# A change to a kernel

A Trainium2 kernel in raw Bass. Each change is traced through the code before it is run; then its result is given, and at the end why.

## The inputs

From the reference program:

~~~python
kernel_name = 'mk_adj_ffn_d1_adj_r2_ca9358'
_drawn_inputs = setup_inputs
def setup_inputs(seed: int=0):
    np.random.seed(seed)
    _w = jnp.asarray
    def _rec_inputs():
        import jax
        import jax.numpy as jnp
        _gk = jax.random.key(seed)
        x = -0.0002928 + 1 * jax.random.normal(jax.random.fold_in(_gk, 1), (64, 128, 128), jnp.float32)
        _w = (1.0 + jnp.arange(128, dtype=jnp.float32)) ** (-0.5)
        _w = _w / _w.mean()
        _pij = jnp.clip(0.015625 * _w[:, None] * _w[None, :], 0.0, 1.0)
        _a = jax.random.uniform(jax.random.fold_in(_gk, 2), (64, 128, 128)) < _pij
        _af = _a.astype(jnp.float32)
        adj = _af
        return (x, adj)
    x, adj = _rec_inputs()
    def _L0_gnn_setup():
        import jax, jax.numpy as jnp
        import numpy as np
        ALPHA = 0.2
        NEG = -9000000000000000.0
        key = jax.random.key(seed)
        k1, k2, k3, k4 = jax.random.split(key, 4)
        B, N, F_in, F_out = (8, 1024, 128, 128)
        x = jax.random.normal(k1, (B, N, F_in), dtype=jnp.float32)
        adj = (jax.random.uniform(k2, (B, N, N)) < 0.05).astype(jnp.float32)
        W = jax.random.normal(k3, (F_in, F_out), jnp.float32) * (1.414 * np.sqrt(2.0 / (F_in + F_out)))
        a = jax.random.normal(k4, (2 * F_out, 1), jnp.float32) * (1.414 * np.sqrt(2.0 / (2 * F_out + 1)))
        return {'input': x, 'adj': adj, 'W': W, 'a': a}
    _L0_gnn_all = _L0_gnn_setup()
    _L0_gnn_in = {k: v for k, v in _L0_gnn_all.items() if k in ('W', 'a')}
    del _L0_gnn_all
    def _L0_ffn_setup():
        import jax, jax.numpy as jnp
        import numpy as np
        TOP_K = 2
        key = jax.random.key(seed)
        ks = jax.random.split(key, 4)
        B, L, D, H, E = (8, 2048, 128, 512, 8)
        s = 0.02
        return {'x': jax.random.normal(ks[0], (B, L, D), jnp.float32), 'Wg': jax.random.normal(ks[1], (D, E), jnp.float32) * s, 'bg': jnp.zeros((E,), jnp.float32), 'W1': jax.random.normal(ks[2], (E, D, H), jnp.float32) * s, 'b1': jnp.zeros((E, H), jnp.float32), 'W2': jax.random.normal(ks[3], (E, H, D), jnp.float32) * s, 'b2': jnp.zeros((E, D), jnp.float32)}
    _L0_ffn_all = _L0_ffn_setup()
    _L0_ffn_in = {k: v for k, v in _L0_ffn_all.items() if k in ('Wg', 'bg', 'W1', 'b1', 'W2', 'b2')}
    del _L0_ffn_all
    return {'x': x, 'adj': adj, 'L0_gnn_W': _L0_gnn_in['W'], 'L0_gnn_a': _L0_gnn_in['a'], 'L0_ffn_Wg': _L0_ffn_in['Wg'], 'L0_ffn_bg': _L0_ffn_in['bg'], 'L0_ffn_W1': _L0_ffn_in['W1'], 'L0_ffn_b1': _L0_ffn_in['b1'], 'L0_ffn_W2': _L0_ffn_in['W2'], 'L0_ffn_b2': _L0_ffn_in['b2']}
def setup_inputs(seed=0):
    import zlib
    import numpy as np
    out = dict(_drawn_inputs(seed))
    spreads = {'L0_ffn_bg': (0.0, 0.1), 'L0_ffn_b1': (0.0, 0.595), 'L0_ffn_b2': (0.0, 0.1)}
    factors = {}
    for name, (base, spread) in spreads.items():
        noise = np.random.default_rng([zlib.crc32(name.encode()), seed]).standard_normal(out[name].shape)
        drawn = base * np.exp(spread * noise) if base else spread * noise
        out[name] = jnp.asarray(drawn.astype(out[name].dtype))
    for name, factor in factors.items():
        out[name] = (out[name] * factor).astype(out[name].dtype)
    return out
~~~

## The kernel

This version passes the check below. Parts that the changes do not touch are left out, as marked.

~~~python
from contextlib import ExitStack
import concourse.bass as bass
from concourse import mybir
ALU = mybir.AluOpType
ACT = mybir.ActivationFunctionType
AX = mybir.AxisListType
F32 = mybir.dt.float32
F32R = mybir.dt.float32r
I32 = mybir.dt.int32
P = 128
ALPHA = 0.2
NEG = -9000000000000000.0
EPS = 1e-5
LOW = -3.0e38
def gat_moe(nc, x, adj, W, a, Wg, bg, W1, b1, W2, b2, out):
    B, N, D = x.shape
    E, _, H = W1.shape
    T = B * N
    G = 4
# ... lines 20 to 33 stand in the diff
    with ExitStack() as ctx:
        def sb(name, shape, dt=F32):
# ... lines 36 to 45 stand in the diff
        lower = sb("lower", [P, P])
        w_gat_s = sb("w_gat_s", [P, D + 1])
        w_gat = w_gat_s[:, 0:D]
        w_gatT = sb("w_gatT", [D, P])
        a_both = sb("a_both", [D, 2])
        a_sum = sb("a_sum", [D, 1])
# ... lines 52 to 60 left out
        mask = sb("mask", [P, 2, G, N])
        xn = sb("xn", [P, 2, G, D])
        RING = 3
        adj_ring = sb("adj_ring", [P, RING, G, N])
        xnT = sb("xnT", [P, G, N])
        h_sb = sb("h_sb", [P, 2, G, D + 1])
        attT = sb("attT", [P, G, N])
        att = sb("att", [P, G, N])
        exp_u = sb("exp_u", [P, G, D])
        xe = sb("xe", [P, G, D])
        xn2T = sb("xn2T", [P, G, N])
        act_h = sb("act_h", [P, 2, C, QUAD])
        WR = 2
        w_raw = sb("w_raw", [P, WR, H])
        w_parts = sb("w_parts", [P, WR, 2, H], F32R)
        xT_hi = sb("xT_hi", [P, 2, QUAD], F32R)
        xT_lo = sb("xT_lo", [P, 2, QUAD], F32R)
        stats = sb("stats", [P, G, 6])
        stats2 = sb("stats2", [P, G, 6])
        mv = sb("mv", [P, 2, 2, G, 2])
        log_var = sb("log_var", [P, 2, G])
        guess = sb("guess", [P, 2, G])
        newton = sb("newton", [P, 2, 2, G])
# ... lines 84 to 86 left out
        edges = sb("edges", [P, 2, 2, G])
        alone = sb("alone", [P, 2, 2, G])
        leaky = sb("leaky", [P, G])
        shift = sb("shift", [P, 2, G])
        expo = sb("expo", [P, 2, G])
# ... lines 92 to 137 stand in the diff
        DESTS = 8
        dest = sb("dest", [P, DESTS, TILES], I32)
        yT = sb("yT", [P, 2, QUAD])
        YS = 4
        y_sb = sb("y_sb", [P, YS, TILES, D])
        XS = 8
        x_in = [sem(f"x_in{i}") for i in range(XS)]
        adj_in = [sem(f"adj_in{i}") for i in range(RING)]
        const_in, bias_in = sem("const_in"), sem("bias_in")
        w_in = [sem(f"w_in{i}") for i in range(WR)]
        w_out = [sem(f"w_out{i}") for i in range(WR)]
        w1_here = [sem(f"w1_here{i}") for i in range(WS)]
# ... lines 150 to 156 stand in the diff
        stats_made, mv_made, stats2_made, mv2_made = sem("stats_made"), sem("mv_made"), sem("stats2_made"), sem("mv2_made")
        log_made, guess_made, newton_step, back_made = sem("log_made"), sem("guess_made"), sem("newton_step"), sem("back_made")
        normed, normed2 = sem("normed"), sem("normed2")
        xT_done, xT_copied = sem("xT_done"), sem("xT_copied")
        h_done, h_copied = sem("h_done"), sem("h_copied")
        mask_made, counted = sem("mask_made"), sem("counted")
        soft_step, soft_exp, att_done = sem("soft_step"), sem("soft_exp"), sem("att_done")
        aT_done, aT_copied = sem("aT_done"), sem("aT_copied")
# ... lines 165 to 174 stand in the diff
        gT_done, gT_high, gT_low = sem("gT_done"), sem("gT_high"), sem("gT_low")
        pre_done, gelu_done, out_done = sem("pre_done"), sem("gelu_done"), sem("out_done")
        yT_copied, y_done, y_copied = sem("yT_copied"), sem("y_done"), sem("y_copied")
        scattered = [sem(f"scattered{i}") for i in range(YS)]
        y_rows_in = [[sem(f"y{k}_in{i}") for i in range(AHEAD)] for k in range(K)]
        y1_gated, first_added, both_added = sem("y1_gated"), sem("first_added"), sem("both_added")
# ... lines 181 to 187 stand in the diff
        def flat(ap):
            return ap.rearrange("p g d -> p (g d)")
        def some(t, j):
            return t[:, j * G:(j + 1) * G, :]
        def norms(t):
            lo = 0 if 0 <= t < NB else 1
            hi = 2 if 0 <= t - 3 < NB else 1
            return (lo, hi) if lo < hi else None
        def group_ending(j):
            return next((n for n, (_, end) in enumerate(GROUPS) if end == j + 1), None)
        def used(slot):
            return len(range(slot, NB, SLOTS))
# ... lines 200 to 203 left out
        def _(sp):
# ... lines 205 to 209 left out
            for t in range(NB):
# ... lines 211 to 215 left out
                if 0 <= e < E:
                    wait(sp, w_low, e - WR + 1)
                    sp.dma_start(w_raw[:, e % WR], W1[e]).then_inc(w_in[e % WR], 16)
                e = t - 5
                if 0 <= e < E:
                    sp.wait_ge(w_low, e + 1)
                    sp.dma_start(w_dram[e], w_parts[:, e % WR].bitcast(F32)).then_inc(w_out[e % WR], 16)
# ... lines 223 to 257 stand in the diff
                             w_dram[bass.ds(whose, 1)].rearrange("o p k h -> (o p) (k h)")).then_inc(w1_here[i % WS], 16)
                wait(sp, out_done, (i - WS + 1) * C)
                sp.dma_start(w2_now[:, i % WS].rearrange("p (c d) -> p c d", d=D),
                             W2[bass.ds(whose, 1)].rearrange("o (c p) d -> p (o c) d", p=P)).then_inc(w2_here[i % WS], 16)
            for s in range(YS):
# ... lines 263 to 269 stand in the diff
                sp.wait_ge(both_added, j + 1)
                if j + AHEAD < NB:
                    fetch(j + AHEAD)
                wait(sp, out_sent[j % AHEAD], j // AHEAD * 16)
                sp.dma_start(out_dram[j], some(x_all, j)).then_inc(out_sent[j % AHEAD], 16)
            for r in range(AHEAD):
                sp.wait_ge(out_sent[r], 16 * NB // AHEAD)
        @block.gpsimd
        def _(pool):
            pool.memset(ident[:], 0.0).then_inc(made, 1)
            pool.wait_ge(made, 1)
            pool.affine_select(out=ident[:], in_=ident[:], compare_op=ALU.not_equal, fill=1.0, base=0,
# ... lines 282 to 336 stand in the diff
                    pool.indirect_dma_start(
                        y_dram, bass.IndirectOffsetOnAxis(ap=dest[:, i % DESTS, t:t + 1], axis=0),
                        y_sb[:, i % YS, t, :], None).then_inc(scattered[i % YS], 16)
            for j in range(NB):
                pool.wait_ge(first_added, j + 1)
                pool.wait_ge(y1_gated, j + 1)
                pool.tensor_tensor(some(x_all, j), some(x_all, j), y_in[1][:, j % AHEAD], ALU.add).then_inc(both_added, 1)
        @block.scalar
        def _(act):
# ... lines 346 to 354 left out
            for t in range(STEPS):
# ... lines 356 to 370 left out
                if has(1):
# ... lines 372 to 374 left out
                    for g in range(G):
                        last = act.activation(xn[:, j % 2, g, :], x_all[:, j * G + g, :], ACT.Identity,
                                              bias=back[:, j % 2, 0, g:g + 1], scale=rstd[:, j % 2, 0, g:g + 1])
                    last.then_inc(normed, 1)
                if has(3):
                    j = t - 3
                    act.wait_ge(u_done, j + 1)
                    wait(act, elu_made, j)
                    act.activation(flat(exp_u), bank[5 + j % 2][:], ACT.Exp).then_inc(u_exp, 1)
                if has(1):
                    j = t - 1
                    act.wait_ge(xT_done, j + 1)
                    wait(act, h_done, j)
                    act.activation(flat(xnT), bank[0][:], ACT.Copy).then_inc(xT_copied, 1)
# ... lines 389 to 395 stand in the diff
                    last.then_inc(normed2, 1)
                if has(2):
                    j = t - 2
                    act.wait_ge(aT_done, j + 1)
                    wait(act, u_done, j)
                    act.activation(flat(attT), bank[1][:], ACT.Copy).then_inc(aT_copied, 1)
                if has(1):
# ... lines 403 to 406 left out
                    for b in range(2):
                        last = act.activation(h_sb[:, j % 2, 2 * b:2 * b + 2, :], bank[3 + b][:, 0:2 * (D + 1)].rearrange(
# ... lines 409 to 423 left out
            regs = [act.alloc_register(f"bias_of{i}") for i in range(8)]
# ... lines 425 to 441 left out
            for j in range(NB):
                act.wait_ge(y_rows_in[1][j % AHEAD], j // AHEAD * 16 + 16)
                for g in range(G):
                    last = act.activation(y_in[1][:, j % AHEAD, g, :], y_in[1][:, j % AHEAD, g, :], ACT.Copy,
# ... lines 446 to 448 left out
        def _(dve):
# ... lines 450 to 453 left out
            def link(instruction):
                done[0] += 1
                instruction.then_inc(route, 1)
                dve.wait_ge(route, done[0])
            def choose(n):
                start, end = GROUPS[n]
                m = (end - start) * G
                graphs = slice(start * G, end * G)
# ... lines 462 to 501 stand in the diff
                dve.tensor_scalar(pay[:, s:s + end - start, :, SECOND], key[:, 1, 0:m].rearrange("p (s g) -> p s g", g=G),
                                  -1.0, float(E), ALU.mult, ALU.add).then_inc(placed, 1)
            newton_steps = 0
            for t in range(STEPS):
                def has(k):
                    return 0 <= t - k < NB
                j0, j2, j3, j5 = t, t - 2, t - 3, t - 5
# ... lines 509 to 576 left out
                if has(2):
# ... lines 578 to 581 left out
                    dve.tensor_tensor(att_a[:], w[4], w[3], ALU.mult).then_inc(soft_step, 1)
                if has(2):
                    dve.wait_ge(soft_step, j2 * SOFT + SOFT)
                    wait(dve, aT_done, j2)
                    for g in range(G):
                        last = dve.tensor_scalar(att[:, g, :], mask[:, e2, g, :], att_a[:, g:g + 1], att_b[:, g:g + 1],
                                                 ALU.mult, ALU.add)
                    last.then_inc(att_done, 1)
                if has(5):
# ... lines 591 to 596 stand in the diff
                                             ).then_inc(elu_made, 1)
                if has(0):
                    dve.wait_ge(adj_in[j0 % RING], j0 // RING * 16 + 16)
                    wait(dve, att_done, j0 - 1)
                    dve.tensor_scalar(mask[:, j0 % 2], adj_ring[:, j0 % RING], 0.0, None, ALU.is_gt).then_inc(mask_made, 1)
                if has(3):
                    dve.wait_ge(elu_made, j3 + 1)
                    dve.scalar_tensor_tensor(flat(some(x_all, j3)), bank[5 + j3 % 2][:], 0.0, flat(xe), ALU.max, ALU.add
# ... lines 605 to 608 left out
                if has(3):
                    dve.wait_ge(x2_done, j3 + 1)
                    for g in range(G):
                        last = dve.bn_stats(stats2[:, g, :], x_all[:, j3 * G + g, :])
# ... lines 613 to 617 left out
                if has(3):
                    dve.wait_ge(stats2_made, j3 + 1)
                    for g in range(G):
                        last = dve.bn_aggr(mv[:, t % 2, 1, g, :], stats2[:, g, :])
                    last.then_inc(mv2_made, 1)
                if has(0):
                    dve.wait_ge(counted, 2 * j0 + 2)
                    dve.tensor_scalar(alone[:, j0 % 2], edges[:, j0 % 2, ::-1, :], 0.0, None, ALU.is_equal)
                n = group_ending(j5)
# ... lines 627 to 648 stand in the diff
            link(dve.reciprocal(gate[:, 0, :], gate[:, 1, :]))
            dve.tensor_tensor(gate[:, 1, :], gap[:], gate[:, 0, :], ALU.mult).then_inc(gates_made, 1)
            regs = [dve.alloc_register(f"bias2_of{i}") for i in range(8)]
            def turned_low(q):
                dve.wait_ge(gT_high, q + 1)
                wait(dve, pre_done, (q - 1) * C)
                dve.tensor_tensor(xT_lo[:, q % 2], bank[0][:], xT_hi[:, q % 2].bitcast(F32), ALU.subtract).then_inc(gT_low, 1)
# ... lines 656 to 662 stand in the diff
                dve.tensor_tensor(dest[:, q % DESTS], which[:, q % 2], xg[:, s, :, TOKEN], ALU.add).then_inc(dest_made, 1)
            find_dest(0)
            turned_low(0)
            for i in range(NQ + 2):
                if i % 4 == 0 and i < NQ:
                    dve.load(regs[i % 8:i % 8 + 4], expert_i[0:1, i:i + 4])
                q = i - 2
                if q >= 0:
                    of_expert = dve.snap(regs[q % 8], min_val=0, max_val=E - 1)
                    dve.wait_ge(out_done, (q + 1) * C)
                    wait(dve, y_done, q - 1)
                    dve.tensor_scalar(yT[:, q % 2], bank[5 + q % 2][:], b2_cols[:, bass.ds(of_expert, 1)], None, ALU.add
                                      ).then_inc(yT_copied, 1)
# ... lines 676 to 681 stand in the diff
                    dve.tensor_copy(flat(y_sb[:, q % YS]), bank[7][:]).then_inc(y_copied, 1)
            for j in range(NB):
                dve.wait_ge(y_rows_in[0][j % AHEAD], j // AHEAD * 16 + 16)
                for g in range(G):
                    last = dve.scalar_tensor_tensor(x_all[:, j * G + g, :], y_in[0][:, j % AHEAD, g, :],
                                                    gate[:, 0, j * G + g:j * G + g + 1], x_all[:, j * G + g, :],
                                                    ALU.mult, ALU.add)
                last.then_inc(first_added, 1)
        @block.tensor
        def _(pe):
# ... lines 692 to 700 left out
            for t in range(STEPS):
                def has(k):
                    return 0 <= t - k < NB
                if has(5):
                    j = t - 5
                    pe.wait_ge(x2T_copied, j + 1)
                    for g in range(G):
                        last = pe.matmul(bank[2][:, g * E:(g + 1) * E], xn2T[:, g, :], w_gate[:], start=True, stop=True)
                    last.then_inc(logit_done, 1)
                if has(1):
# ... lines 711 to 713 left out
                    for g in range(G):
                        last = pe.transpose(bank[0][:, g * N:(g + 1) * N], xn[:, j % 2, g, :], ident[:])
                    last.then_inc(xT_done, 1)
                if has(2):
# ... lines 718 to 720 left out
                    for g in range(G):
                        last = pe.transpose(bank[1][:, g * N:(g + 1) * N], att[:, g, :], ident[:])
                    last.then_inc(aT_done, 1)
                if has(1):
# ... lines 725 to 727 left out
                    for g in range(G):
                        last = pe.matmul(bank[3 + g // 2][:, g % 2 * (D + 1):(g % 2 + 1) * (D + 1)], xnT[:, g, :], w_gat_s[:],
                                         start=True, stop=True)
                    last.then_inc(h_done, 1)
                if has(4):
# ... lines 733 to 735 left out
                    for g in range(G):
                        last = pe.transpose(bank[2][:, g * N:(g + 1) * N], pay[:, j % SLOTS, g, 0:D], ident[:])
                    last.then_inc(x2T_done, 1)
                if has(2):
# ... lines 740 to 742 left out
                    wait(pe, x2_done, j - 1)
                    for g in range(G):
                        last = pe.matmul(bank[5 + j % 2][:, g * D:(g + 1) * D], attT[:, g, :], h_sb[:, j % 2, g, 0:D],
                                         start=True, stop=True)
                    last.then_inc(u_done, 1)
                n = group_ending(t - 5)
                if n is not None:
                    m = (GROUPS[n][1] - GROUPS[n][0]) * G
# ... lines 751 to 761 stand in the diff
                wait(pe, gT_low, q)
                for t in range(TILES):
                    last = pe.transpose(bank[0][:, t * P:(t + 1) * P], xg[:, q % LOADS, t, 0:D], ident[:])
                last.then_inc(gT_done, 1)
            def up(q, c):
                wait(pe, gelu_done, (q - 1) * C + c + 1)
                hidden = slice(c * P, (c + 1) * P)
# ... lines 769 to 780 left out
            def back_turn(q):
                pe.wait_ge(yT_copied, q + 1)
                wait(pe, y_copied, q)
                for t in range(TILES):
                    last = pe.transpose(bank[7][:, t * P:(t + 1) * P], yT[:, q % 2, t * P:(t + 1) * P], ident[:])
# ... lines 786 to 800 left out
def kernel(**inputs):
# ... lines 802 to 811 left out
    shape = inputs['x'].shape
# ... lines 813 to 816 left out
~~~

## The check

Each version is built for the chip and then run in the instruction-level simulator with its race detector on. The run must end, and the outputs must be finite and agree with the reference within bounds. A version can fail by a data race, a semaphore race, a deadlock, NaN or inf, wrong values, a read of memory that it has not written, or a refusal by the build. The simulator fills memory that was never written with NaN and refuses most reads of bytes that still belong to an earlier tile. The race detector takes semaphore waits and drains, with what follows from them, as order. Queue order serves between TensorE's matmuls and transposes, except in the row-tile case below; on another engine it does not order a compute instruction's write after an earlier compute instruction's read, whatever the distance. It also counts as data races, when nothing orders them, two engines on one PSUM bank and 32-partition quadrant, reads included; two matmuls from different row tiles of one tiling mode into one bank and quadrant; and two Pool instructions in which different Q7 cores both read or both write the same 16 partitions, the cores being counted from each operand's start partition. A wait on an engine's compute instruction covers its earlier compute instructions. Most reads of SBUF or PSUM bytes last written under another tensor's name are refused, padding included.

## Change 1, to the kernel above

~~~diff
--- before.py
+++ after.py
@@ -20,14 +20,24 @@
     NB = B // G
     C = H // P
     K = 2
-    TILES = 4
-    QUAD = TILES * P
-    NQ = K * T // QUAD + E - 1
-    REGION = T + QUAD
-    SPARE = E - 1
+    TILES = RUN = 4
+    QUAD = RUN * P
+    PAIRS = E * (E - 1) // 2
+    GROUPS = [(0, 4), (4, 8), (8, 12), (12, 14), (14, 16)]
+    NG = len(GROUPS)
+    GROUP_ROWS = [(end - start) * G * N + PAIRS * (RUN - 1) for start, end in GROUPS]
+    GROUP_START = [sum(GROUP_ROWS[:n]) for n in range(NG)]
+    SORTED = sum(GROUP_ROWS)
+    NQ = (K * SORTED + E * (QUAD - RUN)) // QUAD
+    SPARE = NQ - K * T // QUAD + 1
+    SEGS = NG * E + 1
+    BLANKS = 4
+    EXTRA = -(-(SORTED + SPARE * QUAD) // (BLANKS * P)) * BLANKS * P
+    LANES = EXTRA // (BLANKS * P)
     ROW = D + 2
     TOKEN, SECOND = D, D + 1
     assert N == P and D == P and NB % 2 == 0 and H % P == 0 and E * C + E <= P
+    assert GROUPS[-1][1] == NB and all(rows % RUN == 0 for rows in GROUP_ROWS)
     x_dram = x.rearrange("(b g) n d -> b n g d", g=G)
     adj_dram = adj.rearrange("(b g) n d -> b n g d", g=G)
     out_dram = out.rearrange("(b g) n d -> b n g d", g=G)
@@ -36,10 +46,11 @@
             return ctx.enter_context(nc.sbuf_tensor(name, shape, dt))
         def sem(name):
             return ctx.enter_context(nc.semaphore(name))
-        rows_dram = nc.dram_tensor("rows_dram", (E * REGION + SPARE * QUAD, ROW), F32, kind="Internal").ap()
+        rows_dram = nc.dram_tensor("rows_dram", (EXTRA, ROW), F32, kind="Internal").ap()
         w_dram = nc.dram_tensor("w_dram", (E, P, 2, H), F32, kind="Internal").ap()
-        y_dram = nc.dram_tensor("y_dram", (K * T + (E + E) * QUAD, D), F32, kind="Internal").ap()
-        y_load = y_dram[0:K * T, :].rearrange("(k b g n) d -> b k n g d", k=K, g=G, n=N)
+        run_rows = rows_dram.rearrange("(r t) c -> r (t c)", t=RUN)
+        y_dram = nc.dram_tensor("y_dram", (K * (T + EXTRA), D), F32, kind="Internal").ap()
+        y_load = [y_dram[k * (T + EXTRA):k * (T + EXTRA) + T, :].rearrange("(b g n) d -> b n g d", g=G, n=N) for k in range(K)]
         bank = [ctx.enter_context(nc.psum_tensor(f"bank{i}", [P, 512], F32)) for i in range(8)]
         ident = sb("ident", [P, P])
         ones = sb("ones", [P, P])
@@ -92,46 +103,64 @@
         weigh = sb("weigh", [P, 5, G])
         att_a = sb("att_a", [P, G])
         att_b = sb("att_b", [P, G])
-        SLOTS = 6
+        SLOTS = 8
         pay = sb("pay", [P, SLOTS, G, ROW])
         logits = sb("logits", [P, B, E])
-        MOST = 2 * G
+        MOST = 4 * G
         rev = sb("rev", [P, E])
         rev_i = sb("rev_i", [P, E], I32)
         work = sb("work", [P, 2, MOST, E])
         first = sb("first", [P, K, MOST])
         key = sb("key", [P, K, MOST])
-        chosen = sb("chosen", [P, K, MOST, E])
-        member = sb("member", [P, E, MOST + 1])
-        upto = sb("upto", [P, E, MOST + 1])
-        reset = sb("reset", [P, E, MOST + 1])
-        seat = sb("seat", [P, MOST, E])
-        picked = sb("picked", [P, K, MOST, E])
-        row = sb("row", [P, K, MOST])
-        row_i = sb("row_i", [P, K, B], I32)
-        base_i = sb("base_i", [P, E], I32)
-        base = sb("base", [P, E])
+        chosen = sb("chosen", [P, MOST, E])
+        low_key = sb("low_key", [P, 2, MOST])
+        code = sb("code", [P, MOST])
+        codes = sb("codes", [P, PAIRS])
+        codes_i = sb("codes_i", [P, PAIRS], I32)
+        member_s = sb("member", [P, PAIRS * (MOST + 1)])
+        upto_s = sb("upto", [P, PAIRS * (MOST + 1)])
+        reset_s = sb("reset", [P, 2, PAIRS * (MOST + 1)])
+        picked_s = sb("picked", [P, 2, PAIRS * MOST])
+        row = sb("row", [P, MOST])
+        runs_i = sb("runs_i", [P, 2, PAIRS], I32)
+        runs_end = sb("runs_end", [P, PAIRS])
+        runs = sb("runs", [P, 2, PAIRS, 2])
+        offset = sb("offset", [P, PAIRS])
+        def per_pair(t, m):
+            return t[:, 0:PAIRS * (m + 1)].rearrange("p (b g) -> p b g", g=m + 1)
+        row_i = sb("row_i", [P, B], I32)
         token_i = sb("token_i", [P, B], I32)
         token = sb("token", [P, B])
         gap = sb("gap", [P, B])
         gate = sb("gate", [P, K, B])
-        pad_i = sb("pad_i", [P, E, TILES], I32)
-        y_buf = sb("y_buf", [P, E * TILES * ROW])
-        pad = y_buf[:].rearrange("p (e t c) -> p e t c", e=E, t=TILES)
+        assert LANES * ROW <= 2 * C * QUAD
+        blank = act_h[:].rearrange("p i c q -> p (i c q)")[:, 0:LANES * ROW].rearrange("p (t c) -> p t c", c=ROW)
+        blank_i = sb("blank_i", [P, LANES], I32)
         AHEAD = 4
+        y_buf = sb("y_buf", [P, K * AHEAD * G * D])
         y_in = [y_buf[:, k * AHEAD * G * D:(k + 1) * AHEAD * G * D].rearrange("p (a g d) -> p a g d", a=AHEAD, g=G)
                 for k in range(K)]
         NR = -(-NQ // 4) * 4
         quad_i = sb("quad_i", [P, NR], I32)
         quad = sb("quad", [P, NR])
-        quads = sb("quads", [P, 4, E])
+        place_i = sb("place_i", [P, NR], I32)
+        place_f = sb("place_f", [P, NR])
+        seg = sb("seg", [P, E, SEGS, 2])
+        seg_len, seg_run = (seg[:, :, :, k].rearrange("p e s -> p (e s)") for k in range(2))
+        seg_end = sb("seg_end", [P, E * SEGS])
+        always = sb("always", [P, E * SEGS])
+        seg_shift = sb("seg_shift", [P, E * SEGS])
+        seg_step = sb("seg_step", [P, E * SEGS])
+        quads = sb("quads", [P, 3, E])
         quads_i = sb("quads_i", [P, 2, E], I32)
-        past = sb("past", [P, 2, E, NR])
+        MANY = 4
+        PIECES = [(q, min(q + MANY, NQ)) for q in range(0, NQ, MANY)]
+        past = sb("past", [P, MANY, E * SEGS - 1])
+        past_expert = sb("past_expert", [P, NR, E - 1])
+        run_f = sb("run_f", [P, NR])
+        run_i = sb("run_i", [P, NR], I32)
         expert = sb("expert", [P, NR])
         expert_i = sb("expert_i", [P, NR], I32)
-        start_f = sb("start_f", [P, NR])
-        start_i = sb("start_i", [P, NR], I32)
-        pad_row = sb("pad_row", [P, E], I32)
         LOADS = 3
         xg = sb("xg", [P, LOADS, TILES, ROW])
         which = sb("which", [P, 2, TILES])
@@ -150,7 +179,7 @@
         w2_here = [sem(f"w2_here{i}") for i in range(WS)]
         made, ident_made, tables_made, bias_done, bias_copied = (
             sem("made"), sem("ident_made"), sem("tables_made"), sem("bias_done"), sem("bias_copied"))
-        pad_step, spare_out, pad_made, pads_out = sem("pad_step"), sem("spare_out"), sem("pad_made"), sem("pads_out")
+        blank_step, blank_out = sem("blank_step"), sem("blank_out")
         a_summed, wT_done, wT_copied, ws_done, ws_copied = (
             sem("a_summed"), sem("wT_done"), sem("wT_copied"), sem("ws_done"), sem("ws_copied"))
         w_high, w_low = sem("w_high"), sem("w_low")
@@ -165,10 +194,10 @@
         u_done, u_exp, elu_made, x2_done = sem("u_done"), sem("u_exp"), sem("elu_made"), sem("x2_done")
         x2T_done, x2T_copied = sem("x2T_done"), sem("x2T_copied")
         logit_done, logit_copied = sem("logit_done"), sem("logit_copied")
-        route, scanned, seated, placed = sem("route"), sem("scanned"), sem("seated"), sem("placed")
+        route, scanned, seated, runs_made, placed = sem("route"), sem("scanned"), sem("seated"), sem("runs_made"), sem("placed")
         token_set = sem("token_set")
         sent = [sem(f"sent{i}") for i in range(SLOTS)]
-        counts, experts_known = sem("counts"), sem("experts_known")
+        pairs_spread, experts_known, runs_known = sem("pairs_spread"), sem("experts_known"), sem("runs_known")
         gap_exp, gates_made = sem("gap_exp"), sem("gates_made")
         xg_in = [sem(f"xg_in{i}") for i in range(LOADS)]
         dest_step, dest_made = sem("dest_step"), sem("dest_made")
@@ -181,7 +210,6 @@
         out_sent = [sem(f"out_sent{i}") for i in range(AHEAD)]
         HEAD, SOFT = 3, 10
         STEPS = NB + 6
-        GROUPS = [(j, j + 2) for j in range(0, NB - 2, 2)] + [(NB - 2, NB - 1), (NB - 1, NB)]
         def wait(eng, semaphore, value):
             if value > 0:
                 eng.wait_ge(semaphore, value)
@@ -223,35 +251,13 @@
                 if t == 0:
                     sp.dma_start(b_rows[0:E * C, :], b1.rearrange("e (c p) -> (e c) p", p=P)).then_inc(bias_in, 16)
                     sp.dma_start(b_rows[E * C:E * C + E, :], b2).then_inc(bias_in, 16)
-                if t == 2:
-                    sp.wait_ge(pad_step, 3)
-                    sp.dma_start(rows_dram[E * REGION:E * REGION + SPARE * QUAD, :].rearrange("(e p t) c -> p e (t c)", p=P, t=TILES),
-                                 pad[:, 0:SPARE].rearrange("p e t c -> p e (t c)")).then_inc(spare_out, 16)
-            sp.wait_ge(pad_made, 1)
             sp.wait_ge(experts_known, 1)
-            regs = [sp.alloc_register(f"row_at{i}") for i in range(8)]
             of_expert = [sp.alloc_register(f"weights_of{i}") for i in range(4)]
-            sp.load(regs[0:8], pad_row[0:1, 0:8])
-            for e in range(E):
-                at = sp.snap(regs[e], min_val=0, max_val=E * REGION - QUAD)
-                sp.dma_start(rows_dram[bass.ds(at, QUAD), :].rearrange("(p t) c -> p (t c)", t=TILES),
-                             pad[:, e].rearrange("p t c -> p (t c)")).then_inc(pads_out, 16)
-            for s in range(SLOTS):
-                sp.wait_ge(sent[s], 16 * K * G * used(s))
-            sp.wait_ge(pads_out, 16 * E)
-            sp.wait_ge(spare_out, 16)
             for r in range(WR):
                 sp.wait_ge(w_out[r], 16 * E // WR)
             for i in range(NQ):
                 if i % 4 == 0:
-                    sp.load(regs[i % 8:i % 8 + 4], start_i[0:1, i:i + 4])
                     sp.load(of_expert[0:4], expert_i[0:1, i:i + 4])
-                s = i % LOADS
-                wait(sp, gT_done, i - LOADS + 1)
-                wait(sp, dest_made, i - LOADS + 1)
-                at = sp.snap(regs[i % 8], min_val=0, max_val=E * REGION + (SPARE - 1) * QUAD)
-                sp.dma_start(xg[:, s].rearrange("p t c -> p (t c)"),
-                             rows_dram[bass.ds(at, QUAD), :].rearrange("(p t) c -> p (t c)", t=TILES)).then_inc(xg_in[s], 16)
                 whose = sp.snap(of_expert[i % 4], min_val=0, max_val=E - 1)
                 wait(sp, pre_done, (i - WS + 1) * C)
                 sp.dma_start(w1_now[:, i % WS].rearrange("p k h -> p (k h)").bitcast(F32),
@@ -263,7 +269,7 @@
                 sp.wait_ge(scattered[s], 16 * TILES * len(range(s, NQ, YS)))
             def fetch(j):
                 for k in range(K):
-                    sp.dma_start(y_in[k][:, j % AHEAD], y_load[j, k]).then_inc(y_rows_in[k][j % AHEAD], 16)
+                    sp.dma_start(y_in[k][:, j % AHEAD], y_load[k][j]).then_inc(y_rows_in[k][j % AHEAD], 16)
             for j in range(AHEAD):
                 fetch(j)
             for j in range(NB):
@@ -282,55 +288,85 @@
                                pattern=[[-1, P]], channel_multiplier=1).then_inc(ident_made, 1)
             pool.memset(eps[:], EPS)
             pool.memset(ones[:], 1.0)
-            pool.memset(reset[:], 1.0)
-            pool.memset(member[:], 0.0)
+            pool.memset(reset_s[:], 1.0)
+            pool.memset(member_s[:], 0.0)
             pool.iota(rev_i[:], pattern=[[-1, E]], base=E, channel_multiplier=0)
-            pool.iota(base_i[:], pattern=[[REGION, E]], base=0, channel_multiplier=0)
             pool.iota(token_i[:], pattern=[[P, B]], base=0, channel_multiplier=1)
-            pool.iota(quad_i[:], pattern=[[1, NR]], base=0, channel_multiplier=0)
-            pool.iota(pad_i[:], pattern=[[QUAD, E], [1, TILES]], base=K * T, channel_multiplier=TILES)
+            for h in range(1, E):
+                pool.iota(codes_i[:, h * (h - 1) // 2:h * (h - 1) // 2 + h], pattern=[[-1, h]], base=E * (E - h) + E,
+                          channel_multiplier=0)
             pool.memset(lower[:], 1.0).then_inc(made, 1)
             pool.wait_ge(made, 2)
             pool.affine_select(out=lower[:], in_=lower[:], compare_op=ALU.is_ge, fill=0.0, base=-1,
                                pattern=[[1, P]], channel_multiplier=-1)
-            pool.memset(reset[:, :, 0:1], 0.0)
-            for dst, src in ((rev[:], rev_i[:]), (base[:], base_i[:]), (token[:], token_i[:]), (quad[:], quad_i[:])):
+            for which_reset, m in enumerate((MOST, MOST // 2)):
+                pool.memset(per_pair(reset_s[:, which_reset], m)[:, :, 0:1].rearrange("p b o -> p (b o)"), 0.0)
+            for dst, src in ((rev[:], rev_i[:]), (token[:], token_i[:]), (codes[:], codes_i[:])):
                 last = pool.tensor_copy(dst, src)
             last.then_inc(tables_made, 1)
-            pool.memset(y_buf[:], 0.0).then_inc(pad_step, 1)
-            pool.wait_ge(pad_step, 1)
-            pool.memset(pad[:, :, :, SECOND:SECOND + 1].rearrange("p e t c -> p e (t c)"), -1.0)
-            pool.tensor_copy(pad[:, :, :, TOKEN], pad_i[:]).then_inc(pad_step, 1)
-            pool.wait_ge(pad_step, 2)
-            pool.tensor_copy(pad_i[:], pad[:, :, :, TOKEN]).then_inc(pad_step, 1)
-            pool.wait_ge(tables_made, 1)
+            pool.memset(blank[:], 0.0)
+            pool.iota(blank_i[:], pattern=[[1, LANES]], base=T, channel_multiplier=LANES).then_inc(blank_step, 1)
+            pool.wait_ge(blank_step, 1)
+            pool.memset(blank[:, :, SECOND:SECOND + 1].rearrange("p t c -> p (t c)"), -1.0)
+            pool.tensor_copy(blank[:, :, TOKEN], blank_i[:]).then_inc(blank_step, 1)
+            blanks = rows_dram.rearrange("(n p t) c -> n p (t c)", n=BLANKS, p=P)
+            for n in range(BLANKS):
+                pool.wait_ge(blank_step, n + 2)
+                pool.dma_start(blanks[n], blank.rearrange("p t c -> p (t c)")).then_inc(blank_out, 16)
+                pool.wait_ge(blank_out, 16 * n + 16)
+                if n < BLANKS - 1:
+                    pool.tensor_scalar(blank[:, :, TOKEN], blank[:, :, TOKEN], float(P * LANES), None, ALU.add
+                                       ).then_inc(blank_step, 1)
+            pool.memset(always[:], 1.0)
+            pool.iota(quad_i[:], pattern=[[1, NR]], base=0, channel_multiplier=0)
+            pool.iota(place_i[:], pattern=[[P, NR]], base=0, channel_multiplier=1)
+            pool.memset(seg[:, :, 0:SEGS - 1, :].rearrange("p e s k -> p e (s k)"), 0.0)
+            pool.memset(seg[:, :, SEGS - 1:SEGS, 1:2].rearrange("p e s k -> p (e s k)"), float(SORTED // RUN)).then_inc(made, 1)
+            pool.wait_ge(made, 3)
+            for dst, src in ((quad[:], quad_i[:]), (place_f[:], place_i[:])):
+                last = pool.tensor_copy(dst, src)
+            last.then_inc(tables_made, 1)
             for t in range(STEPS):
                 e = t - 2
                 if 0 <= e < E:
                     pool.wait_ge(w_high, e + 1)
                     pool.tensor_tensor(w_parts[:, e % WR, 1], w_raw[:, e % WR], w_parts[:, e % WR, 0].bitcast(F32), ALU.subtract
                                        ).then_inc(w_low, 1)
-                if t == 3:
-                    pool.wait_ge(spare_out, 16)
-                    pool.tensor_scalar(pad[:, :, :, TOKEN], pad[:, :, :, TOKEN], float(E * QUAD), None, ALU.add
-                                       ).then_inc(pad_made, 1)
                 if 0 <= t - 4 < NB:
                     j = t - 4
-                    wait(pool, sent[j % SLOTS], 16 * K * G * (j // SLOTS))
+                    wait(pool, sent[j % SLOTS], 16 * G * (j // SLOTS))
                     pool.tensor_copy(pay[:, j % SLOTS, :, TOKEN], token[:, j * G:(j + 1) * G]).then_inc(token_set, 1)
-                n = group_ending(t - 5)
+                n = group_ending(t - 6)
                 if n is not None:
                     start, end = GROUPS[n]
+                    pool.wait_ge(runs_made, n + 1)
+                    for h in range(1, E):
+                        b = h * (h - 1) // 2
+                        pool.tensor_copy(seg[:, h, n * E:n * E + h, :], runs[:, n % 2, b:b + h, :])
+                        last = pool.tensor_copy(seg[:, 0:h, n * E + h, :], runs[:, n % 2, b:b + h, :])
+                    last.then_inc(pairs_spread, 1)
                     pool.wait_ge(placed, n + 1)
                     pool.wait_ge(normed2, end)
                     pool.wait_ge(token_set, end)
                     for j in range(start, end):
                         for g in range(G):
-                            for k in range(K):
-                                pool.indirect_dma_start(
-                                    rows_dram, bass.IndirectOffsetOnAxis(ap=row_i[:, k, j * G + g:j * G + g + 1], axis=0),
-                                    pay[:, j % SLOTS, g, :], None).then_inc(sent[j % SLOTS], 16)
+                            pool.indirect_dma_start(
+                                rows_dram, bass.IndirectOffsetOnAxis(ap=row_i[:, j * G + g:j * G + g + 1], axis=0),
+                                pay[:, j % SLOTS, g, :], None).then_inc(sent[j % SLOTS], 16)
+            for s in range(SLOTS):
+                pool.wait_ge(sent[s], 16 * G * used(s))
+            def gather(q):
+                s = q % LOADS
+                pool.wait_ge(runs_known, q // MANY + 1)
+                wait(pool, gT_done, q - LOADS + 1)
+                wait(pool, dest_made, q - LOADS + 1)
+                pool.indirect_dma_start(xg[:, s].rearrange("p t c -> p (t c)"), None, run_rows,
+                                        bass.IndirectOffsetOnAxis(ap=run_i[:, q:q + 1], axis=0)).then_inc(xg_in[s], 16)
+            for q in range(LOADS):
+                gather(q)
             for i in range(NQ):
+                if i >= 1 and i + LOADS - 1 < NQ:
+                    gather(i + LOADS - 1)
                 pool.wait_ge(dest_made, i + 1)
                 pool.wait_ge(y_copied, i + 1)
                 for t in range(TILES):
@@ -389,7 +425,7 @@
                 if has(4):
                     j = t - 4
                     act.wait_ge(back_made, t)
-                    wait(act, sent[j % SLOTS], 16 * K * G * (j // SLOTS))
+                    wait(act, sent[j % SLOTS], 16 * G * (j // SLOTS))
                     for g in range(G):
                         last = act.activation(pay[:, j % SLOTS, g, 0:D], x_all[:, j * G + g, :], ACT.Identity,
                                               bias=back[:, (t - 1) % 2, 1, g:g + 1], scale=rstd[:, (t - 1) % 2, 1, g:g + 1])
@@ -462,40 +498,49 @@
                 rev_all = rev[:].unsqueeze(1).to_broadcast([P, m, E])
                 def over_experts(ap):
                     return ap.unsqueeze(2).to_broadcast([P, m, E])
-                if n > 0:
-                    before = (GROUPS[n - 1][1] - GROUPS[n - 1][0]) * G
-                    link(dve.tensor_copy(member[:, :, 0:1], upto[:, :, before:before + 1]))
+                member = per_pair(member_s, m)
                 source = logits[:, graphs]
                 for k in range(K):
                     link(dve.tensor_reduce(first[:, k, 0:m], source, AX.X, ALU.max))
                     link(dve.tensor_tensor(work[:, 0, 0:m], source, over_experts(first[:, k, 0:m]), ALU.is_ge))
                     link(dve.tensor_tensor(work[:, 0, 0:m], work[:, 0, 0:m], rev_all, ALU.mult))
                     link(dve.tensor_reduce(key[:, k, 0:m], work[:, 0, 0:m], AX.X, ALU.max))
-                    link(dve.tensor_tensor(chosen[:, k, 0:m], over_experts(key[:, k, 0:m]), rev_all, ALU.is_equal))
                     if k == 0:
-                        link(dve.scalar_tensor_tensor(work[:, 1, 0:m], chosen[:, 0, 0:m], LOW, logits[:, graphs],
+                        link(dve.tensor_tensor(chosen[:, 0:m], over_experts(key[:, k, 0:m]), rev_all, ALU.is_equal))
+                        link(dve.scalar_tensor_tensor(work[:, 1, 0:m], chosen[:, 0:m], LOW, logits[:, graphs],
                                                       ALU.mult, ALU.add))
                         source = work[:, 1, 0:m]
-                link(dve.tensor_tensor(member[:, :, 1:m + 1], chosen[:, 0, 0:m].rearrange("p b e -> p e b"),
-                                       chosen[:, 1, 0:m].rearrange("p b e -> p e b"), ALU.add))
-                wait(dve, seated, n)
-                w = MOST + 1
-                for e in range(E if m < MOST else 1):
-                    v = [t[:, e, 0:m + 1] if m < MOST else t[:].rearrange("p e b -> p (e b)") for t in (upto, reset, member)]
-                    last = dve.tensor_tensor_scan(v[0], v[1], v[2], 0.0, ALU.mult, ALU.add)
-                last.then_inc(scanned, 1)
+                dve.tensor_tensor(low_key[:, 0, 0:m], key[:, 0, 0:m], key[:, 1, 0:m], ALU.min)
+                link(dve.tensor_tensor(low_key[:, 1, 0:m], key[:, 0, 0:m], key[:, 1, 0:m], ALU.max))
+                link(dve.scalar_tensor_tensor(code[:, 0:m], low_key[:, 0, 0:m], float(E), low_key[:, 1, 0:m], ALU.mult, ALU.add))
+                if m < MOST:
+                    link(dve.memset(member[:, :, 0:1].rearrange("p b o -> p (b o)"), 0.0))
+                link(dve.tensor_tensor(member[:, :, 1:m + 1], code[:, 0:m].unsqueeze(1).to_broadcast([P, PAIRS, m]),
+                                       codes[:].unsqueeze(2).to_broadcast([P, PAIRS, m]), ALU.is_equal))
+                size = PAIRS * (m + 1)
+                dve.tensor_tensor_scan(upto_s[:, 0:size], reset_s[:, 0 if m == MOST else 1, 0:size], member_s[:, 0:size], 0.0,
+                                       ALU.mult, ALU.add).then_inc(scanned, 1)
             def place(n):
                 start, end = GROUPS[n]
                 m = (end - start) * G
                 graphs = slice(start * G, end * G)
+                seats = bank[7][:, 0:PAIRS * m].rearrange("p (b g) -> p b g", g=m)
+                totals = bank[7][:, PAIRS * m:PAIRS * m + PAIRS]
+                lens, starts = runs[:, n % 2, :, 0], runs[:, n % 2, :, 1]
+                picked = [picked_s[:, k, 0:PAIRS * m].rearrange("p (b g) -> p b g", g=m) for k in range(2)]
                 dve.wait_ge(seated, n + 1)
-                link(dve.tensor_tensor(seat[:, 0:m].rearrange("p b e -> p e b"),
-                                       bank[7][:, 0:E * m].rearrange("p (e b) -> p e b", e=E),
-                                       base[:].unsqueeze(2).to_broadcast([P, E, m]), ALU.add))
-                link(dve.tensor_tensor(picked[:, :, 0:m], chosen[:, :, 0:m],
-                                       seat[:, 0:m].unsqueeze(1).to_broadcast([P, K, m, E]), ALU.mult))
-                link(dve.tensor_reduce(row[:, :, 0:m], picked[:, :, 0:m], AX.X, ALU.add))
-                dve.tensor_copy(row_i[:, :, graphs], row[:, :, 0:m])
+                wait(dve, pairs_spread, n - 1)
+                link(dve.tensor_scalar(runs_i[:, 0], totals, float(RUN - 1), None, ALU.add))
+                link(dve.tensor_scalar(runs_i[:, 1], runs_i[:, 0], 2, None, ALU.logical_shift_right))
+                link(dve.tensor_copy(lens, runs_i[:, 1]))
+                link(dve.tensor_tensor_scan(runs_end[:], ones[:, 0:PAIRS], lens, float(GROUP_START[n] // RUN), ALU.mult, ALU.add))
+                dve.tensor_tensor(starts, runs_end[:], lens, ALU.subtract).then_inc(runs_made, 1)
+                dve.wait_ge(runs_made, n + 1)
+                link(dve.tensor_scalar(offset[:], starts, float(RUN), None, ALU.mult))
+                link(dve.tensor_tensor(picked[0], seats, offset[:].unsqueeze(2).to_broadcast([P, PAIRS, m]), ALU.add))
+                link(dve.tensor_tensor(picked[1], picked[0], per_pair(member_s, m)[:, :, 1:m + 1], ALU.mult))
+                link(dve.tensor_reduce(row[:, 0:m], picked[1].rearrange("p b g -> p g b"), AX.X, ALU.add))
+                dve.tensor_copy(row_i[:, graphs], row[:, 0:m])
                 dve.tensor_tensor(gap[:, graphs], first[:, 1, 0:m], first[:, 0, 0:m], ALU.subtract)
                 s = start % SLOTS
                 dve.wait_ge(token_set, end)
@@ -591,6 +636,9 @@
                     dve.wait_ge(logit_done, j5 + 1)
                     dve.tensor_tensor(some(logits, j5), bank[2][:, 0:G * E].rearrange("p (g e) -> p g e", g=G),
                                       b_gate[:].unsqueeze(1).to_broadcast([P, G, E]), ALU.add).then_inc(logit_copied, 1)
+                n = group_ending(j5 - 1)
+                if n is not None:
+                    place(n)
                 if has(3):
                     dve.wait_ge(u_exp, j3 + 1)
                     dve.scalar_tensor_tensor(flat(xe), flat(exp_u), 1.0, flat(some(x_all, j3)), ALU.min, ALU.add
@@ -627,22 +675,35 @@
                 if n is not None:
                     dve.wait_ge(logit_copied, j5 + 1)
                     choose(n)
-                    place(n)
-            dve.wait_ge(counts, 1)
-            total = bank[7][:, 0:E]
-            link(dve.tensor_scalar(quads_i[:, 0, :], total, float(QUAD - 1), None, ALU.add))
-            link(dve.tensor_scalar(quads_i[:, 1, :], quads_i[:, 0, :], 9, None, ALU.logical_shift_right))
-            link(dve.tensor_copy(quads[:, 0, :], quads_i[:, 1, :]))
-            link(dve.tensor_tensor_scan(quads[:, 1, :], ones[:, 0:E], quads[:, 0, :], 0.0, ALU.mult, ALU.add))
-            link(dve.tensor_scalar(quads[:, 2, :], quads[:, 0, :], float(-QUAD), float(REGION), ALU.mult, ALU.add))
-            link(dve.tensor_tensor(pad_row[:], total, base[:], ALU.add))
-            link(dve.tensor_tensor(past[:, 0], quad[:].unsqueeze(1).to_broadcast([P, E, NR]),
-                                   quads[:, 1, :].unsqueeze(2).to_broadcast([P, E, NR]), ALU.is_ge))
-            link(dve.tensor_tensor(past[:, 1], past[:, 0], quads[:, 2, :].unsqueeze(2).to_broadcast([P, E, NR]), ALU.mult))
-            link(dve.tensor_reduce(expert[:], past[:, 0, 0:E - 1].rearrange("p e s -> p s e"), AX.X, ALU.add))
-            link(dve.tensor_reduce(start_f[:], past[:, 1].rearrange("p e s -> p s e"), AX.X, ALU.add))
-            link(dve.tensor_copy(expert_i[:], expert[:]))
-            dve.scalar_tensor_tensor(start_i[:], quad[:], float(QUAD), start_f[:], ALU.mult, ALU.add).then_inc(experts_known, 1)
+            dve.wait_ge(tables_made, 2)
+            dve.wait_ge(pairs_spread, NG)
+            link(dve.tensor_reduce(quads[:, 0, :], seg[:, :, 0:SEGS - 1, 0], AX.X, ALU.add))
+            link(dve.tensor_scalar(quads_i[:, 0, :], quads[:, 0, :], float(P - 1), None, ALU.add))
+            link(dve.tensor_scalar(quads_i[:, 1, :], quads_i[:, 0, :], 7, None, ALU.logical_shift_right))
+            link(dve.tensor_copy(quads[:, 1, :], quads_i[:, 1, :]))
+            link(dve.scalar_tensor_tensor(seg[:, :, SEGS - 1, 0], quads[:, 1, :], float(P), quads[:, 0, :], ALU.mult, ALU.subtract))
+            link(dve.tensor_tensor_scan(quads[:, 2, :], ones[:, 0:E], quads[:, 1, :], 0.0, ALU.mult, ALU.add))
+            link(dve.tensor_tensor(past_expert[:], quad[:].unsqueeze(2).to_broadcast([P, NR, E - 1]),
+                                   quads[:, 2, 0:E - 1].unsqueeze(1).to_broadcast([P, NR, E - 1]), ALU.is_ge))
+            link(dve.tensor_reduce(expert[:], past_expert[:], AX.X, ALU.add))
+            dve.tensor_copy(expert_i[:], expert[:]).then_inc(experts_known, 1)
+            last = E * SEGS - 1
+            link(dve.tensor_tensor_scan(seg_end[:], always[:], seg_len, 0.0, ALU.mult, ALU.add))
+            link(dve.tensor_tensor(seg_shift[:], seg_run, seg_end[:], ALU.subtract))
+            link(dve.tensor_tensor(seg_shift[:], seg_shift[:], seg_len, ALU.add))
+            link(dve.tensor_tensor(seg_step[:, 0:last], seg_shift[:, 1:last + 1], seg_shift[:, 0:last], ALU.subtract))
+            def find_runs(n):
+                some_quads = slice(*PIECES[n])
+                many = PIECES[n][1] - PIECES[n][0]
+                shape = [P, many, last]
+                link(dve.tensor_tensor(past[:, 0:many], place_f[:, some_quads].unsqueeze(2).to_broadcast(shape),
+                                       seg_end[:, 0:last].unsqueeze(1).to_broadcast(shape), ALU.is_ge))
+                link(dve.tensor_tensor(past[:, 0:many], past[:, 0:many],
+                                       seg_step[:, 0:last].unsqueeze(1).to_broadcast(shape), ALU.mult))
+                link(dve.tensor_reduce(run_f[:, some_quads], past[:, 0:many], AX.X, ALU.add))
+                dve.scalar_tensor_tensor(run_i[:, some_quads], run_f[:, some_quads], seg_shift[:, 0:1], place_f[:, some_quads],
+                                         ALU.add, ALU.add).then_inc(runs_known, 1)
+            find_runs(0)
             dve.wait_ge(experts_known, 1)
             dve.wait_ge(gap_exp, 1)
             link(dve.tensor_scalar(gate[:, 1, :], gap[:], 1.0, None, ALU.add))
@@ -656,7 +717,7 @@
             def find_dest(q):
                 s = q % LOADS
                 dve.wait_ge(xg_in[s], q // LOADS * 16 + 16)
-                dve.tensor_scalar(which[:, q % 2], xg[:, s, :, SECOND], expert[:, q:q + 1], float(T), ALU.is_equal, ALU.mult
+                dve.tensor_scalar(which[:, q % 2], xg[:, s, :, SECOND], expert[:, q:q + 1], float(T + EXTRA), ALU.is_equal, ALU.mult
                                   ).then_inc(dest_step, 1)
                 dve.wait_ge(dest_step, q + 1)
                 wait(dve, scattered[(q - DESTS) % YS], 16 * TILES * ((q - DESTS) // YS + 1))
@@ -676,6 +737,8 @@
                 if i + 1 < NQ:
                     turned_low(i + 1)
                     find_dest(i + 1)
+                if i % 2 == 0 and i // 2 + 1 < len(PIECES):
+                    find_runs(i // 2 + 1)
                 if q >= 0:
                     dve.wait_ge(y_done, q + 1)
                     wait(dve, scattered[q % YS], 16 * TILES * (q // YS))
@@ -751,11 +814,10 @@
                     pe.wait_ge(scanned, n + 1)
                     pe.wait_ge(bias_copied, 1)
                     wait(pe, placed, n)
-                    pe.matmul(bank[7][:, 0:E * m], lower[:], member[:, :, 1:m + 1], start=True, stop=False)
-                    pe.matmul(bank[7][:, 0:E * m], ones[:], upto[:, :, 0:m], start=False, stop=True).then_inc(seated, 1)
-            m = (GROUPS[-1][1] - GROUPS[-1][0]) * G
-            pe.wait_ge(placed, len(GROUPS))
-            pe.matmul(bank[7][:, 0:E], ones[:], upto[:, :, m], start=True, stop=True).then_inc(counts, 1)
+                    pe.matmul(bank[7][:, 0:PAIRS * m], lower[:], per_pair(member_s, m)[:, :, 1:m + 1], start=True, stop=False)
+                    pe.matmul(bank[7][:, 0:PAIRS * m], ones[:], per_pair(upto_s, m)[:, :, 0:m], start=False, stop=True)
+                    pe.matmul(bank[7][:, PAIRS * m:PAIRS * m + PAIRS], ones[:], per_pair(upto_s, m)[:, :, m], start=True, stop=True
+                              ).then_inc(seated, 1)
             pe.wait_ge(experts_known, 1)
             def turn(q):
                 pe.wait_ge(xg_in[q % LOADS], q // LOADS * 16 + 16)
~~~

### Trace

1. The hunks, in order.
- Constants: RUN=4, PAIRS=28, five GROUPS, SORTED, NQ, SEGS, EXTRA, LANES.
- DRAM: `rows_dram` gets EXTRA rows and a view `run_rows`; `y_dram` becomes two planes.
- SBUF: SLOTS 6 to 8, MOST 8 to 16, pair tables, `seg*`, `past`, `run_i`; `blank` is placed over `act_h`.
- Semaphores: `blank_step`, `blank_out`, `runs_made`, `pairs_spread`, `runs_known` are added; the pad semaphores and `counts` go.
- SP: pad writes and the `xg` loads are removed.
- Pool: blank fill, `seg` copies, one scatter per graph, and `gather(q)` for `xg`.
- ACT: the `sent` threshold is halved.
- DVE: new `choose` and `place` (one step later), segment tables, `find_runs`, factor `T + EXTRA`.
- PE: the pair matmuls, with totals in bank 7.

2. Sizes. B=64, NB=16, T=8192. GROUP_ROWS are 16·128+84=2132 three times and 8·128+84=1108 twice, so SORTED=8612, and 2132 and 1108 both divide by 4. NQ=(17224+4064)//512=41, SPARE=10, SEGS=41, EXTRA=27·512=13824, LANES=27. LANES·ROW=3510 fits in 4096. The assertions hold.

3. Do the blank rows reach DRAM in order? Pool waits `blank_step` n+2, sends, waits `blank_out` 16n+16, and only then adds 3456 to TOKEN. Row (n·128+p)·27+t gets token T plus that row number. Pool leaves this block after `blank_out` 64, so later row scatters come after it. ACT reuses `act_h` only after a chain through `xg_in`, which Pool starts later. No fault.

4. Are the pair codes right? `rev` is 8-e, so the smaller key belongs to the higher expert h and code = 8(8-h)+(8-l). The iota for h has base 8(8-h)+8 and step -1, the same numbers. For m=16, `member_s` keeps Pool's zero columns at stride 17; for m=8 the DVE memset puts zeros at stride 9. `reset_s` has one plane for each stride. The scan restarts at every pair.

5. Bank 7: 28·16=448 columns of seats plus 28 totals make 476, within one bank of 512. The third matmul has `start=True`, which by the Trainium skill's PSUM page clears written bits and not data; seats are already complete, so they survive. `wait(pe, placed, n)` orders the next group's write after DVE's reads.

6. Can `choose(n+1)` overwrite `first` or `key` while `place(n)` still reads them? The tightest case is place(3) at t=19 and choose(4) at t=20. Between them DVE issues the logits add, and `dve.wait_ge(logit_copied, j5 + 1)` waits on it; that wait covers the earlier reads. For `member_s` and `upto_s`, `place(n)` has waited `seated` n+1 before `choose(n+1)` begins.

7. Slots of `pay`. Batch 8 reuses slot 0 at t=12 and waits `sent[0]` ≥ 64; group 0 is sent by Pool at t=9, four graphs at 16 each. Batch 12 reuses slot 4 at t=16, after group 1 at t=13. Group starts modulo 8 are 0, 4, 0, 4, 6, so no slice wraps. The first phase runs through: place(4) falls at t=21, the last step.

8. Segment arithmetic. `runs` is copied into `seg[h]` and `seg[0:h]`, with `pairs_spread` protecting the double buffer. Run number is place plus `seg_shift[0]` plus the steps of every passed end, which telescopes to the current segment's shift. The largest run is 2153+1279=3432, below 3456. Gather indices stay in bounds.

9. The moved load: who issues `xg` now, and behind what? SP formerly issued it in a stream of its own. Now Pool does `for q in range(LOADS): gather(q)`, covering quads 0, 1 and 2, and afterwards, in its scatter loop:
`if i >= 1 and i + LOADS - 1 < NQ: gather(i + LOADS - 1)`
`pool.wait_ge(dest_made, i + 1)`
`pool.wait_ge(y_copied, i + 1)`
Trip i=0 gathers nothing and waits `dest_made` ≥ 1 and `y_copied` ≥ 1. Quad 3 is gathered only on entering trip 1. Thus gather(3) lies behind the wait `y_copied` ≥ 1 in Pool's program.

10. When does DVE give the first `y_copied`? The only printed increment is `dve.tensor_copy(flat(y_sb[:, q % YS]), bank[7][:]).then_inc(y_copied, 1)` with q=i-2, so quad 0 is copied at DVE's i=2. In that trip the code order is: the `yT` write for q=0; then `if i + 1 < NQ:` with `turned_low(3)` and `find_dest(3)`; then `find_runs(2)`; then the `y_done` wait and the copy.

By hand:
- Before the loop, `find_dest(0)` and `turned_low(0)` use quad 0, gathered.
- i=0 uses quad 1 and i=1 uses quad 2, both gathered in Pool's prefix. No `y_copied` yet.
- i=2: `yT` for quad 0 is written, then `turned_low(3)` and `find_dest(3)` are due.

11. What does quad 3 need? `find_dest(3)` has s=0 and waits `xg_in[0]` ≥ 3//3·16+16=32. Gather(0) brought only 16; the other 16 come from gather(3). `turned_low(3)` comes even sooner and waits `gT_high` ≥ 4. Its producer's lines are partly left out, but PE's `turn(3)` itself opens with `pe.wait_ge(xg_in[q % LOADS], ...)` at the same 32, so quad 3 cannot be turned without the gather. Even granting `turned_low(3)`, `find_dest(3)` blocks alone.

12. The cycle: DVE at i=2 waits for quad 3's rows; these need gather(3); Pool is in trip 0 at `y_copied` ≥ 1; that increment stands after `find_dest(3)` on DVE. Could another stream break it? SP no longer touches `xg`. Larger prefix? `range(LOADS)` is exactly three. Could Pool skip its wait? It has none conditional. No data value enters, so every schedule stops here.

13. Remaining place: tokens of blank rows. SECOND=-1 makes `which` zero, so a blank row goes to row T+r of the first plane for every expert reading it. All experts' filler starts at run 2153, and padding inside a pair's run is read by both experts. Two scatters of nearby quads could then write one row, and `y_sb` reuse orders only q after q-4. That depends on the routing, and on how indirect writes are checked. It cannot arise before the stop: no scatter is issued while `y_copied` is 0.

14. Weighing. The pair tables, seats, blank rows, slots and run numbers hold as traced. The duplicate blank destinations are a possible race that lies behind the stop. The circular wait among Pool's trip 0, gather(3) and DVE's trip 2 is certain and met first in the expert phase. The SBUF total cannot be formed from the printed lines. The forecast is that the run hangs.

Verdict before the run: it deadlocks (chance of passing: 3 in 100).

### Result

The version deadlocked.

~~~text
DeadlockException: Deadlock detected!
simulate(): machine quiescent with 5 timeline(s) still parked — deadlock:
  Core 0: PE waits for PL, PL waits for DVE, DVE waits for ACT, ACT waits for PE.
  Core 0: PE is stuck at I-7504 (EventSemaphore, just before kernel.py:826): xg_in0 (Sem185) is 16 and must be >= 32. PL I-1225 (DMACopy, kernel.py:363) would add 16, but comes 10 instructions after I-1209, where PL is stuck; 12 more instructions would add to it.
  Core 0: PL is stuck at I-1209 (RegisterMove, just before kernel.py:373): y_copied (Sem198) is 0 and must be >= 1. DVE I-5881 (TensorCopy, kernel.py:745) would add 1, but comes 8 instructions after I-5867, where DVE is stuck; 40 more instructions would add to it.
  Core 0: DVE is stuck at I-5867 (EventSemaphore, just before kernel.py:716): gT_high (Sem191) is 3 and must be >= 4. ACT I-2776 (Activation, kernel.py:464) would add 1, but comes 1 instruction after I-2775, where ACT is stuck; 37 more instructions would add to it.
  Core 0: ACT is stuck at I-2775 (EventSemaphore, just before kernel.py:464): gT_done (Sem190) is 3 and must be >= 4. PE I-7508 (Matmult, kernel.py:826) would add 1, but comes 4 instructions after I-7504, where PE is stuck; 37 more instructions would add to it.
  Core 0: SP is stuck at I-9591 (FusedRegOps, just before kernel.py:266): out_done (Sem195) is 5 and must be >= 8. PE I-7511 (Matmult, kernel.py:842) would add 1, but comes 6 instructions after I-7504, where PE is stuck; 158 more instructions would add to it.
~~~

## Trying a fix

Steps 9 to 12 found this fault: PE lacks `xg_in0` 32, Pool holds at `y_copied` 0 of 1, and DVE and ACT complete the ring. The repair must put `gather(i + LOADS)` ahead of trip i's `y_copied` wait.

~~~diff
--- before.py
+++ after.py
@@ -366,6 +366,6 @@
                 gather(q)
             for i in range(NQ):
-                if i >= 1 and i + LOADS - 1 < NQ:
-                    gather(i + LOADS - 1)
+                if i + LOADS < NQ:
+                    gather(i + LOADS)
                 pool.wait_ge(dest_made, i + 1)
                 pool.wait_ge(y_copied, i + 1)
~~~

Trip i now gathers quad i+3 after `gT_done` and `dest_made` reach i+1, both due before DVE's trip i+2, so the ring opens. Each piece of `run_i` is made in time, and the slot's readers stay covered. The remaining risk is step 13: an expert with three quads lets its filler and its predecessor's filler write one blank row of `y_dram` with no order from `y_sb` reuse, if indirect writes are checked row by row. Chance of passing: 62 in 100.

The patched version passed the check.

The run confirms that the schedule completes; the patched version was not run on a chip. The patch cures the fault, keeps three `xg` slots and gives up no part of the change. The word "must" in the cause is too strong: with the old trip order, `LOADS = 4` would also open the ring, if the space allows. The pass does not show that the shared blank rows of step 13 are written in a fixed order under another routing.

## Why change 1 failed

An increment placed behind a wait in one engine's stream cannot serve what that wait depends on. The rule comes from the code. Before the change the `xg` loads stood in SP's loop, where no printed line waits `y_copied`, so they could run ahead of Pool's scatters. A chip would hang too, since no data value or timing enters.

The trace in hindsight. Steps 9 to 12 decided it, with the right cause.

Step 8 is false in "The largest run is 2153+1279=3432". Gathered places end at 41·128−1=5247 and at least 4096 places hold real runs, so filler offsets reach at most 1151, giving at most 3304, still below 3456.

Step 11 rested partly on left-out lines for `gT_high`; the message confirms that ACT produces it. Step 3's claim about ACT and `act_h` also leans on left-out lines.

Step 13's doubt, shared blank destinations, is also in the patched version, which passed the check. Those rows, from T to T+EXTRA−1, lie outside both `y_load` slices, so they are not read back.

To carry over. When a load moves from one engine's queue into another engine's loop that also waits for later results, compare, for each blocking wait of that loop, the number of loads issued before it with the furthest item that the other engines need before they can satisfy it.
